# A change to a kernel

A Trainium2 kernel in raw Bass. Each change is traced through the code before it is run; then its result is given, and at the end why.

## The inputs

The reference program's inputs, by name, type and shape:

~~~text
x: float32 [16, 64, 128]
ctx_1024: float32 [16, 64, 128]
L0_attn_Wqkv: float32 [384, 128]
L0_attn_bqkv: float32 [384]
L0_attn_Wo: float32 [128, 128]
L0_attn_bo: float32 [128]
L0_xattn_wq: float32 [128, 128]
L0_xattn_wk: float32 [128, 128]
L0_xattn_wv: float32 [128, 128]
L0_xattn_wo: float32 [128, 128]
L0_ffn_gate_w: float32 [8, 128]
L0_ffn_w_up: float32 [8, 256, 128]
L0_ffn_w_down: float32 [8, 128, 256]
L0_ffn_expert_bias: float32 [8]
~~~

## The kernel

This version passes the check below.

~~~python
from contextlib import ExitStack
import concourse.bass as bass
from concourse import mybir
ALU = mybir.AluOpType
ACT = mybir.ActivationFunctionType
F32 = mybir.dt.float32
BF16 = mybir.dt.bfloat16
U32 = mybir.dt.uint32
F32R = mybir.dt.float32r
AX = mybir.AxisListType
P = 128
D = 128
B, L = 16, 64
TILES = B * L // P
CHUNKS = TILES // 2
J, HD = 16, 8
QUAD = 4
GROUPS = 8
PAIRS = GROUPS // 2
S = 64
NB = 4
NF = 32
TOP = 4
EXPERTS, HIDDEN = 8, 256
EPS = 1e-5
SCALE = float(HD) ** -0.5
HIGH = 0xFFFFF000
W_K, W_V, W_O2, W_Q, W_O, W_GATE = 0, 128, 256, 384, 512, 640
R_BQKV, R_BO, R_EBIAS, R_LEN = 0, 384, 512, 520
C_ID = 0
C_ODD = 128
C_POW = C_ODD + 2
C_FWD = C_POW + 2
C_INV = C_FWD + D
C_REL = C_INV + 3 * NB * L
C_HEAD = C_REL + 8
C_IOTA = C_HEAD + J
C_LEN = C_IOTA + 8
SLOTS = {
    "cdft": (7.36, 11.02, 19.21, 22.15),
    "cproj": (10.93, 19.62, 19.76, 28.54),
    "st1": (-2.86, 5.79, 14.36, 21.8),
    "nm1": (0.66, 6.88, 15.87, 23.14),
    "xt": (1.79, 8.04, 16.95, 24.45),
    "qkv": (2.52, 8.96, 17.9, 25.12),
    "ft": (2.82, 9.91, 18.67, 26.21),
    "fv": (3.49, 10.36, 19.06, 26.54),
    "score": (6.08, 12.16, 21.11, 28.43),
    "exp": (6.8, 13.25, 23.07, 29.92),
    "flip": (8.28, 14.93, 25.34, 30.94),
    "vtr": (12.46, 19.52, 27.68, 35.9),
    "pv": (17.82, 22.22, 29.91, 37.43),
    "vt2": (18.81, 22.68, 31.45, 38.93),
    "wo": (19.74, 24.09, 32.52, 39.56),
    "st2": (20.09, 24.32, 36.07, 40.45),
    "nm2": (21.2, 25, 36.44, 43.31),
    "dft": (22.26, 26.25, 37.27, 44.39),
    "qp": (22.43, 26.77, 37.91, 44.78),
    "corr": (23.46, 28.08, 39.54, 45.88),
    "g": (25.95, 30.17, 41.8, 48.67),
    "ov": (26.79, 30.91, 43.32, 49.82),
    "y2": (27.28, 32.12, 44.4, 50.52),
    "st3": (28.98, 33.65, 45.19, 50.86),
    "nm3": (29.8, 34.36, 45.37, 53.19),
    "xt3": (30.92, 36.35, 47.52, 54.75),
    "gate": (31.42, 37.17, 47.81, 55.24),
    "wt": (32.76, 38.36, 50.02, 57.56),
    "wb": (33.11, 38.87, 50.85, 62.05),
}
PARTS = {"qkv": 2, "ft": 2, "fv": 2, "score": QUAD, "exp": QUAD, "flip": QUAD, "vtr": 2, "wb": EXPERTS // 2, "wsplit": EXPERTS // 2}
PART_STEP = {"qkv": 0.98, "ft": 0.9, "score": 1.11, "vtr": 0.88, "exp": 0.99, "flip": 0.99, "wb": 0.91, "fv": 1.26, "wsplit": 0.05}
UNIT = {"up": 0.71, "sq": 1.79, "down": 3.07}
UNIT_START = (33.1, 42.71, 51.17, 71.52)
UNIT_STEP = (0.91, 0.61, 0.64, 0.1)
CHUNK_END = {"acc": 3.93, "fin": 8.36}
WSPLIT = 17.11
def steps():
    found = [(WSPLIT + PART_STEP["wsplit"] * part, "wsplit", 0, part) for part in range(PARTS["wsplit"])]
    for name, slots in SLOTS.items():
        for a in range(CHUNKS):
            for part in range(PARTS.get(name, 1)):
                found.append((slots[a] + PART_STEP.get(name, 1) * part, name, a, part))
    for a in range(CHUNKS):
        for e in range(EXPERTS):
            for name, slot in UNIT.items():
                found.append((UNIT_START[a] + UNIT_STEP[a] * e + slot, name, EXPERTS * a + e, 0))
        for name, slot in CHUNK_END.items():
            found.append((UNIT_START[a] + UNIT_STEP[a] * (EXPERTS - 1) + slot, name, a, 0))
    found.sort(key=lambda x: round(x[0], 4))
    return [x[1:] for x in found]
STEPS = steps()
RING = 7
TURN = ("xt", "cdft", "cproj", "vtr", "vt2", "dft", "g", "ov", "xt3", "gate", "wt", "wb")
WORK = ("qkv", "pv", "wo", "qp", "corr", "y2", "fin")
def numbered(names):
    return {step: n for n, step in enumerate(x for x in STEPS if x[0] in names)}
def decoder_layer(nc, x, ctxt, w_qkv, w_mid, w_up, w_down, rows, consts, sel, idb, out):
    with ExitStack() as ctx:
        def sb(name, shape, dt=F32):
            return ctx.enter_context(nc.sbuf_tensor(name, shape, dt))
        def sem(name):
            return ctx.enter_context(nc.semaphore(name))
        x_sb = sb("x_sb", [P, TILES, D])
        c_sb = sb("c_sb", [P, TILES, D])
        x12 = sb("x12", [P, TILES, D])
        xn = sb("xn", [P, TILES, D])
        stat = sb("stat", [P, 3 * CHUNKS, 2, 6])
        mv = sb("mv", [P, 3 * CHUNKS, 2, 2])
        rstd = sb("rstd", [P, 3 * CHUNKS, 2])
        xt = sb("xt", [P, 2, 2 * P])
        wqkv_sb = sb("wqkv_sb", [P, 3 * D])
        wmid_sb = sb("wmid_sb", [P, W_GATE + EXPERTS])
        wup_sb = sb("wup_sb", [P, EXPERTS, HIDDEN])
        whi = sb("whi", [P, EXPERTS, HIDDEN], F32R)
        wlo = sb("wlo", [P, EXPERTS, HIDDEN], F32R)
        wdn_sb = sb("wdn_sb", [P, EXPERTS, 2, D])
        row_sb = sb("row_sb", [P, R_LEN])
        con = sb("con", [P, C_LEN])
        identb = sb("identb", [P, P], BF16)
        selb = sb("selb", [3 * EXPERTS, EXPERTS, P], BF16)
        nat = sb("nat", [P, 2, 3, J, 32])
        vrow = sb("vrow", [P, 2, D])
        feat = sb("feat", [P, 3, 2, 2, GROUPS, S])
        negm = sb("negm", [P, CHUNKS, QUAD, GROUPS])
        praw = sb("praw", [P, QUAD, GROUPS * S])
        prob = sb("prob", [P, 2, QUAD, PAIRS, P])
        vkey = sb("vkey", [P, 2, 2, PAIRS, P])
        onat = sb("onat", [P, J, 32])
        rden = sb("rden", [P, J, 2])
        vals = sb("vals", [P, 2, 2, D])
        valsT = sb("valsT", [P, 2, 2 * P])
        cx = sb("cx", [P, 2, 4 * P])
        kv = sb("kv", [P, CHUNKS, 4 * P])
        qf = sb("qf", [P, 2, 2 * P])
        prod = sb("prod", [P, 2, 4, D])
        topv = sb("topv", [P, CHUNKS, NB, 8])
        topi = sb("topi", [P, CHUNKS, NB, 8], U32)
        topr = sb("topr", [P, CHUNKS, NB, 8], U32)
        dif = sb("dif", [P, CHUNKS, NB, TOP])
        ex = sb("ex", [P, CHUNKS, NB, TOP])
        exs = sb("exs", [P, CHUNKS, NB])
        exr = sb("exr", [P, CHUNKS, NB])
        wgt = sb("wgt", [P, CHUNKS, NB, TOP])
        hit = sb("hit", [P, NB, 8, TOP])
        w8 = sb("w8", [P, CHUNKS, NB, 8])
        mix = sb("mix", [P, 2, NB, J, 8])
        mixT = sb("mixT", [P, NB, D])
        ovT = sb("ovT", [P, 2, NB, HD, J // 2])
        xn3T = sb("xn3T", [P, 2, 2 * P])
        xtop = sb("xtop", [P, 2, 2 * P], U32)
        xhi = sb("xhi", [P, 2, 2 * P], F32R)
        xlo = sb("xlo", [P, 2, 2 * P], F32R)
        eg = sb("eg", [P, CHUNKS, 2, EXPERTS])
        eg1 = sb("eg1", [P, CHUNKS, 2, EXPERTS])
        gate = sb("gate", [P, CHUNKS, 2, EXPERTS])
        biased = sb("biased", [P, CHUNKS, 2, EXPERTS])
        bestv = sb("bestv", [P, CHUNKS, 2, 8])
        besti = sb("besti", [P, CHUNKS, 2, 8], U32)
        pick = sb("pick", [P, CHUNKS, 2, EXPERTS, 2])
        picked = sb("picked", [P, CHUNKS, 2, EXPERTS])
        wtok = sb("wtok", [P, CHUNKS, 2, EXPERTS])
        rest = sb("rest", [P, CHUNKS, 2, 2, EXPERTS])
        wparts = sb("wparts", [P, CHUNKS, 2, 3 * EXPERTS], BF16)
        wT = sb("wT", [3 * EXPERTS, 2, 2 * P], BF16)
        wb_sb = sb("wb_sb", [P, 2, EXPERTS, 2 * P])
        wtop = wb_sb[:, 1].bitcast(U32)
        rel = sb("rel", [P, 2, 4 * P])
        hid = sb("hid", [P, 3, 4 * P])
        accT = sb("accT", [P, 2 * P])
        fin = x_sb
        ps = ctx.enter_context(nc.psum_tensor("ps", [P, 8, 512], F32))
        acc_ps = ps[:, RING, :]
        turn_at, work_at, ring_at = numbered(TURN), numbered(WORK), numbered(TURN + WORK + ("score", "flip", "up"))
        def psum(name, a, part=0):
            return ps[:, ring_at[(name, a, part)] % RING, :]
        ld_x0, ld_x = sem("ld_x0"), sem("ld_x")
        ld_c = sem("ld_c")
        ld_id, ld_con, ld_wqkv, ld_mid, ld_up, ld_dn, ld_row, ld_sel = (
            sem(n) for n in ("ld_id", "ld_con", "ld_wqkv", "ld_mid", "ld_up", "ld_dn", "ld_row", "ld_sel"))
        zeroed = sem("zeroed")
        xb_ready = sem("xb_ready")
        stats_ready = sem("stats_ready")
        agg = sem("agg")
        veps_ready = sem("veps_ready")
        rstd_ready = sem("rstd_ready")
        norm_ready = sem("norm_ready")
        turn_full = sem("turn_full")
        turn_free = sem("turn_free")
        work_full = sem("work_full")
        work_free = sem("work_free")
        score_full = sem("score_full")
        score_free = sem("score_free")
        max_ready = sem("max_ready")
        exp_ready = sem("exp_ready")
        flip_full = sem("flip_full")
        flip_free = sem("flip_free")
        vnat_ready = sem("vnat_ready")
        nat_ready = sem("nat_ready")
        qkt_ready = sem("qkt_ready")
        vt_ready = sem("vt_ready")
        rden_ready = sem("rden_ready")
        vals_ready = sem("vals_ready")
        prod_ready = sem("prod_ready")
        prodc_ready = sem("prodc_ready")
        top_val = sem("top_val")
        dif_ready = sem("dif_ready")
        ex_ready = sem("ex_ready")
        tk = sem("tk")
        w8_ready = sem("w8_ready")
        mix_ready = sem("mix_ready")
        best_ready = sem("best_ready")
        split_ready = sem("split_ready")
        z_full = sem("z_full")
        z_free = sem("z_free")
        hid_ready = sem("hid_ready")
        down_done = sem("down_done")
        acct_ready = sem("acct_ready")
        wtop_ready, whi_ready, wlo_ready = sem("wtop_ready"), sem("whi_ready"), sem("wlo_ready")
        xtop_ready, xhi_ready, xlo_ready = sem("xtop_ready"), sem("xhi_ready"), sem("xlo_ready")
        stored = sem("stored")
        ident = con[:, C_ID:C_ID + P]
        block = ctx.enter_context(nc.Block())
        @block.sync
        def _(sp):
            xv = x.rearrange("(t p) d -> p t d", p=P)
            ov = out.rearrange("(t p) d -> p t d", p=P)
            cv = ctxt.rearrange("(t p) d -> p t d", p=P)
            sp.dma_start(x_sb[:, 0:2, :], xv[:, 0:2, :]).then_inc(ld_x0, 16)
            sp.dma_start(wqkv_sb[:], w_qkv).then_inc(ld_wqkv, 16)
            sp.dma_start(c_sb[:], cv).then_inc(ld_c, 16)
            sp.dma_start(x_sb[:, 2:TILES, :], xv[:, 2:TILES, :]).then_inc(ld_x, 16)
            sp.dma_start(wup_sb[:].rearrange("p e h -> p (e h)"), w_up).then_inc(ld_up, 16)
            sp.dma_start(wdn_sb[:].rearrange("p e c n -> p (e c n)"), w_down).then_inc(ld_dn, 16)
            sp.dma_start(selb[:].rearrange("k e p -> k (e p)"), sel).then_inc(ld_sel, 16)
            sp.dma_start(identb[:], idb).then_inc(ld_sel, 16)
            for name, a, part in STEPS:
                if name == "fin":
                    sp.wait_ge(work_free, work_at[("fin", a, 0)] + 1)
                    sp.dma_start(ov[:, 2 * a:2 * a + 2, :], fin[:, 2 * a:2 * a + 2, :]).then_inc(stored, 16)
            sp.wait_ge(stored, 16 * CHUNKS)
        @block.gpsimd
        def _(pool):
            nc.gpsimd.memset(nat[:], 0.0).then_inc(zeroed, 1)
            pool.wait_ge(zeroed, 1)
            pool.wait_ge(ld_id, 16)
            parity = con[:, C_ODD:C_ODD + 2].unsqueeze(1)
            for t in range(2):
                nc.gpsimd.tensor_copy(nat[:, t, 2, :, 2 * HD:2 * HD + 2], parity.broadcast_to([P, J, 2])).then_inc(zeroed, 1)
            def rsqrt(n):
                pool.wait_ge(stats_ready, 2 * (n + 1))
                if n == 0:
                    pool.wait_ge(ld_id, 16)
                nc.gpsimd.tensor_scalar(rstd[:, n, :], mv[:, n, :, 1], EPS, None, ALU.add).then_inc(veps_ready, 1)
                pool.wait_ge(veps_ready, n + 1)
                nc.gpsimd.tensor_tensor(rstd[:, n, :], rstd[:, n, :], con[:, C_POW:C_POW + 2], ALU.pow).then_inc(rstd_ready, 1)
            norms = 0
            for name, a, part in STEPS:
                if name in ("st1", "st2", "st3"):
                    rsqrt(norms)
                    norms += 1
                if name == "score" and a == 0 and part == 0:
                    pool.wait_ge(ld_row, 16)
                    pool.wait_ge(ld_x, 16)
                    nc.gpsimd.tensor_tensor(x12[:], x_sb[:], row_sb[:, R_BO:R_BO + D].unsqueeze(1).broadcast_to([P, TILES, D]),
                                            ALU.add).then_inc(xb_ready, 1)
                if name == "qkv":
                    t = part
                    pool.wait_ge(work_free, work_at[("qkv", a, t)] + 1)
                    if a:
                        pool.wait_ge(vt_ready, 2 * (a - 1) + t + 1)
                    nc.gpsimd.tensor_tensor(
                        nat[:, t, 2, :, 0:2 * HD].rearrange("p j (g d) -> p j g d", d=HD),
                        vrow[:, t].rearrange("p (j d) -> p j d", d=HD).unsqueeze(2).broadcast_to([P, J, 2, HD]),
                        parity.unsqueeze(3).broadcast_to([P, J, 2, HD]), ALU.mult).then_inc(vnat_ready, 1)
                if name == "wsplit":
                    two = slice(2 * part, 2 * part + 2)
                    pool.wait_ge(wtop_ready, part + 1)
                    nc.gpsimd.tensor_tensor(wlo[:, two], wup_sb[:, two], wtop[:, two].bitcast(F32), ALU.subtract).then_inc(wlo_ready, 1)
                if name == "xt3":
                    pool.wait_ge(xtop_ready, a + 1)
                    if a >= 2:
                        pool.wait_ge(z_full, EXPERTS * (a - 1))
                    nc.gpsimd.tensor_copy(xhi[:, a % 2, :], xtop[:, a % 2, :].bitcast(F32)).then_inc(xhi_ready, 1)
                    nc.gpsimd.tensor_tensor(xlo[:, a % 2, :], xn3T[:, a % 2, :], xtop[:, a % 2, :].bitcast(F32),
                                            ALU.subtract).then_inc(xlo_ready, 1)
                if name == "corr":
                    pool.wait_ge(w8_ready, a + 1)
                    if a >= 2:
                        pool.wait_ge(turn_full, turn_at[("g", a - 2, 0)] + 1)
                    for b in range(NB):
                        nc.gpsimd.tensor_tensor(
                            mix[:, a % 2, b], w8[:, a, b, :].unsqueeze(1).broadcast_to([P, J, 8]),
                            con[:, C_HEAD:C_HEAD + J].unsqueeze(2).broadcast_to([P, J, 8]), ALU.mult).then_inc(mix_ready, 1)
        @block.scalar
        def _(act):
            act.dma_start(con[:, 0:C_FWD], consts[:, 0:C_FWD]).then_inc(ld_id, 16)
            act.dma_start(row_sb[:], rows.partition_broadcast(P)).then_inc(ld_row, 16)
            act.dma_start(con[:, C_FWD:C_LEN], consts[:, C_FWD:C_LEN]).then_inc(ld_con, 16)
            act.dma_start(wmid_sb[:], w_mid).then_inc(ld_mid, 16)
            def turn(step, dst, src):
                act.wait_ge(turn_full, turn_at[step] + 1)
                nc.scalar.copy(dst, src).then_inc(turn_free, 1)
            for step in STEPS:
                name, a, part = step
                turn_ps = psum(*step) if name in TURN else None
                if name == "xt":
                    if a >= 2:
                        act.wait_ge(work_full, work_at[("qkv", a - 2, 1)] + 1)
                    turn(step, xt[:, a % 2, :], turn_ps[:, 0:2 * P])
                if name == "cdft":
                    if a >= 2:
                        act.wait_ge(turn_full, turn_at[("cproj", a - 2, 0)] + 1)
                    turn(step, cx[:, a % 2, :], turn_ps)
                if name == "cproj":
                    turn(step, kv[:, a, :], turn_ps)
                if name == "vtr":
                    if a >= 2:
                        act.wait_ge(work_full, work_at[("pv", a - 2, 0)] + 1)
                    turn(step, vkey[:, a % 2, part], turn_ps.rearrange("p (i n) -> p i n", n=P))
                if name == "exp":
                    act.wait_ge(score_free, QUAD * a + part + 1)
                    nc.scalar.activation(praw[:, part], praw[:, part], ACT.Exp, scale=SCALE).then_inc(exp_ready, 1)
                if name == "flip":
                    act.wait_ge(flip_full, QUAD * a + part + 1)
                    if a >= 2:
                        act.wait_ge(work_full, work_at[("pv", a - 2, 0)] + 1)
                    nc.scalar.copy(prob[:, a % 2, part], psum(*step).rearrange("p (i n) -> p i n", n=P)).then_inc(flip_free, 1)
                if name == "vt2":
                    if a >= 2:
                        act.wait_ge(work_full, work_at[("wo", a - 2, 0)] + 1)
                    act.wait_ge(turn_full, turn_at[step] + 1)
                    for t in range(2):
                        for g in range(2):
                            last = nc.scalar.copy(
                                valsT[:, a % 2, P * t:P * (t + 1)].rearrange("p (c g r) -> p c g r", g=2, r=4)[:, :, g],
                                turn_ps[:, P * g:P * (g + 1)].rearrange("p (q t c) -> p t q c", q=QUAD, t=2)[:, t].rearrange(
                                    "p q (i r) -> p q i r", r=4))
                    last.then_inc(turn_free, 1)
                if name == "dft":
                    if a >= 2:
                        act.wait_ge(work_full, work_at[("qp", a - 2, 0)] + 1)
                    turn(step, qf[:, a % 2, :], turn_ps[:, 0:2 * P])
                if name == "corr":
                    act.wait_ge(dif_ready, a + 1)
                    nc.scalar.activation(ex[:, a], dif[:, a], ACT.Exp).then_inc(ex_ready, 1)
                if name == "g":
                    if a >= 1:
                        act.wait_ge(turn_full, turn_at[("ov", a - 1, 0)] + 1)
                    turn(step, mixT[:], turn_ps.rearrange("p (b n) -> p b n", n=D))
                if name == "ov":
                    if a >= 2:
                        act.wait_ge(work_full, work_at[("y2", a - 2, 0)] + 1)
                    turn(step, ovT[:, a % 2].rearrange("p b d h -> p b h d"),
                         turn_ps[:, 0:NB * L].rearrange("p (b h d) -> p b h d", b=NB, d=HD))
                if name == "xt3":
                    if a >= 2:
                        act.wait_ge(turn_full, turn_at[("gate", a - 2, 0)] + 1)
                        act.wait_ge(xlo_ready, a - 1)
                    turn(step, xn3T[:, a % 2, :], turn_ps[:, 0:2 * P])
                if name == "gate":
                    act.wait_ge(turn_full, turn_at[step] + 1)
                    nc.scalar.activation(eg[:, a].rearrange("p t e -> p (t e)"), turn_ps[:, 0:2 * EXPERTS], ACT.Exp,
                                         scale=-1.0).then_inc(turn_free, 1)
                if name == "wt":
                    if a >= 2:
                        act.wait_ge(turn_full, turn_at[("wb", a - 2, EXPERTS // 2 - 1)] + 1)
                    turn(step, wT[:, a % 2, :], turn_ps.bitcast(BF16)[0:3 * EXPERTS, 0:2 * P])
                if name == "wsplit":
                    two = slice(2 * part, 2 * part + 2)
                    act.wait_ge(wtop_ready, part + 1)
                    nc.scalar.copy(whi[:, two], wtop[:, two].bitcast(F32)).then_inc(whi_ready, 1)
                if name == "wb":
                    if a == 1:
                        act.wait_ge(whi_ready, EXPERTS // 2)
                        act.wait_ge(wlo_ready, EXPERTS // 2)
                    if a >= 2:
                        act.wait_ge(z_free, EXPERTS * (a - 2) + 2 * part + 2)
                    turn(step, wb_sb[:, a % 2, 2 * part:2 * part + 2, :], turn_ps.rearrange("p (e t) -> p e t", e=2))
                if name == "sq":
                    act.wait_ge(z_free, a + 1)
                    if a >= 3:
                        act.wait_ge(down_done, a - 2)
                    nc.scalar.activation(hid[:, a % 3, :], rel[:, a % 2, :], ACT.Square).then_inc(hid_ready, 1)
                if name == "acc":
                    act.wait_ge(down_done, EXPERTS * (a + 1))
                    if a:
                        act.wait_ge(work_full, work_at[("fin", a - 1, 0)] + 1)
                    nc.scalar.copy(accT[:], acc_ps[:, 0:2 * P]).then_inc(acct_ready, 1)
        @block.vector
        def _(dve):
            chain = [0]
            def link(ins):
                chain[0] += 1
                ins.then_inc(tk, 1)
                dve.wait_ge(tk, chain[0])
            def stats(n, src, a):
                for t in range(2):
                    nc.vector.bn_stats(stat[:, n, t, :], src[:, 2 * a + t, :]).then_inc(agg, 1)
                for t in range(2):
                    dve.wait_ge(agg, 2 * n + t + 1)
                    nc.vector.bn_aggr(mv[:, n, t, :], stat[:, n, t, :]).then_inc(stats_ready, 1)
            def normalise(n, dst, src, a):
                dve.wait_ge(rstd_ready, n + 1)
                dve.wait_ge(stats_ready, 2 * (n + 1))
                for t in range(2):
                    nc.vector.tensor_scalar(dst[:, 2 * a + t, :], src[:, 2 * a + t, :], mv[:, n, t, 0:1], rstd[:, n, t:t + 1],
                                            ALU.subtract, ALU.mult).then_inc(norm_ready, 1)
            def work(name, a, part=0):
                use = work_at[(name, a, part)]
                dve.wait_ge(work_full, use + 1)
                return psum(name, a, part)
            norm_no = {}
            for name, a, part in STEPS:
                if name in ("st1", "st2", "st3"):
                    if name == "st1":
                        dve.wait_ge(ld_x if a else ld_x0, 16)
                    norm_no[(name[2], a)] = len(norm_no)
                    stats(norm_no[(name[2], a)], {"1": x_sb, "2": x12, "3": x12}[name[2]], a)
                if name == "nm1":
                    normalise(norm_no[("1", a)], xn, x_sb, a)
                if name == "qkv":
                    t = part
                    if a == 0:
                        dve.wait_ge(zeroed, 3)
                        dve.wait_ge(ld_row, 16)
                    if a > 0:
                        dve.wait_ge(qkt_ready, 4 * (a - 1) + 2 * (t + 1))
                    bias = row_sb[:, R_BQKV:R_BQKV + 3 * D].rearrange("p (c d) -> p c d", d=HD)
                    proj = work(name, a, t)[:, 0:3 * D].rearrange("p (c d) -> p c d", d=HD)
                    nc.vector.tensor_tensor(nat[:, t, 0:2, :, 0:HD].rearrange("p c j d -> p (c j) d"),
                                            proj[:, 0:2 * J], bias[:, 0:2 * J], ALU.add).then_inc(nat_ready, 1)
                    if a > 0:
                        dve.wait_ge(vnat_ready, 2 * (a - 1) + t + 1)
                    nc.vector.tensor_tensor(vrow[:, t].rearrange("p (j d) -> p j d", d=HD), proj[:, 2 * J:3 * J],
                                            bias[:, 2 * J:3 * J], ALU.add).then_inc(work_free, 1)
                if name == "ft":
                    t = part
                    dve.wait_ge(nat_ready, 2 * a + t + 1)
                    if a >= 2:
                        dve.wait_ge(score_full, QUAD * (a - 1))
                    for c in range(2):
                        nc.vector.transpose(feat[:, c, a % 2, t].rearrange("p h (j r) -> p j h r", j=J),
                                            nat[:, t, c, :, :]).then_inc(qkt_ready, 1)
                if name == "fv":
                    t = part
                    dve.wait_ge(vnat_ready, 2 * a + t + 1)
                    if a >= 2:
                        dve.wait_ge(turn_full, turn_at[("vtr", a - 2, 1)] + 1)
                    nc.vector.transpose(feat[:, 2, a % 2, t].rearrange("p h (j r) -> p j h r", j=J),
                                        nat[:, t, 2, :, :]).then_inc(vt_ready, 1)
                if name == "score":
                    dve.wait_ge(score_full, QUAD * a + part + 1)
                    if a:
                        dve.wait_ge(flip_full, QUAD * (a - 1) + part + 1)
                    s_ps = psum(name, a, part).rearrange("p (h s) -> p h s", s=S)
                    nc.vector.tensor_reduce(negm[:, a, part, :], s_ps, AX.X, ALU.max, negate=True).then_inc(max_ready, 1)
                    dve.wait_ge(max_ready, QUAD * a + part + 1)
                    nc.vector.tensor_tensor(praw[:, part].rearrange("p (h s) -> p h s", s=S), s_ps,
                                            negm[:, a, part, :].unsqueeze(2).broadcast_to([P, GROUPS, S]),
                                            ALU.add).then_inc(score_free, 1)
                if name == "pv":
                    if a:
                        dve.wait_ge(vals_ready, 2 * a)
                    nc.vector.transpose(onat[:], work(name, a).rearrange("p (h j r) -> p j h r", h=GROUPS, j=J)).then_inc(work_free, 1)
                    dve.wait_ge(work_free, work_at[(name, a, 0)] + 1)
                    nc.vector.reciprocal(rden[:], onat[:, :, 2 * HD:2 * HD + 2]).then_inc(rden_ready, 1)
                    dve.wait_ge(rden_ready, a + 1)
                    if a >= 2:
                        dve.wait_ge(turn_full, turn_at[("vt2", a - 2, 0)] + 1)
                    for g in range(2):
                        nc.vector.tensor_tensor(
                            vals[:, a % 2, g].rearrange("p (j d) -> p j d", d=HD), onat[:, :, HD * g:HD * (g + 1)],
                            rden[:, :, g:g + 1].broadcast_to([P, J, HD]), ALU.mult).then_inc(vals_ready, 1)
                if name == "wo":
                    if a == 0:
                        dve.wait_ge(xb_ready, 1)
                    both = x12[:, 2 * a:2 * a + 2, :]
                    nc.vector.tensor_tensor(both, work(name, a)[:, 0:2 * D].rearrange("p (t n) -> p t n", n=D), both,
                                            ALU.add).then_inc(work_free, 1)
                    dve.wait_ge(work_free, work_at[(name, a, 0)] + 1)
                if name == "nm2":
                    dve.wait_ge(turn_full, turn_at[("xt", a, 0)] + 1)
                    normalise(norm_no[("2", a)], xn, x12, a)
                if name == "qp":
                    if a >= 2:
                        dve.wait_ge(work_full, work_at[("corr", a - 2, 0)] + 1)
                    dve.wait_ge(turn_free, turn_at[("cproj", a, 0)] + 1)
                    spec = work(name, a)
                    nc.vector.tensor_tensor(prod[:, a % 2, 0:2, :], spec[:, 0:2 * D].rearrange("p (i c) -> p i c", c=D),
                                            kv[:, a, 0:2 * D].rearrange("p (i c) -> p i c", c=D), ALU.mult).then_inc(prod_ready, 1)
                    nc.vector.tensor_tensor(prod[:, a % 2, 3, :], spec[:, 0:D], kv[:, a, D:2 * D], ALU.mult).then_inc(prodc_ready, 1)
                    nc.vector.tensor_tensor(prod[:, a % 2, 2, :], spec[:, D:2 * D], kv[:, a, 0:D], ALU.mult).then_inc(work_free, 1)
                    dve.wait_ge(prodc_ready, 2 * a + 1)
                    dve.wait_ge(work_free, work_at[(name, a, 0)] + 1)
                    nc.vector.tensor_tensor(prod[:, a % 2, 2, :], prod[:, a % 2, 2, :], prod[:, a % 2, 3, :],
                                            ALU.subtract).then_inc(prodc_ready, 1)
                if name == "corr":
                    corr = work(name, a)[:, 0:NB * L].rearrange("p (b s) -> p b s", s=L)
                    for b in range(NB):
                        nc.vector.max(topv[:, a, b, :], corr[:, b, :]).then_inc(top_val, 1)
                    for b in range(NB):
                        dve.wait_ge(top_val, NB * a + b + 1)
                        last = nc.vector.max_index(topi[:, a, b, :], topv[:, a, b, :], corr[:, b, :])
                    last.then_inc(work_free, 1)
                    dve.wait_ge(work_free, work_at[(name, a, 0)] + 1)
                    nc.vector.tensor_tensor(dif[:, a], topv[:, a, :, 0:TOP], topv[:, a, :, 0:1].broadcast_to([P, NB, TOP]),
                                            ALU.subtract).then_inc(dif_ready, 1)
                    if a:
                        dve.wait_ge(w8_ready, a)
                    link(nc.vector.tensor_single_scalar(topr[:, a], topi[:, a], HD - 1, ALU.bitwise_and))
                    if a == 0:
                        dve.wait_ge(ld_con, 16)
                    link(nc.vector.tensor_tensor(
                        hit[:], topr[:, a, :, 0:TOP].unsqueeze(2).broadcast_to([P, NB, 8, TOP]),
                        con[:, C_REL:C_REL + 8].unsqueeze(1).unsqueeze(3).broadcast_to([P, NB, 8, TOP]), ALU.is_equal))
                    dve.wait_ge(ex_ready, a + 1)
                    link(nc.vector.tensor_reduce(exs[:, a], ex[:, a], AX.X, ALU.add))
                    link(nc.vector.reciprocal(exr[:, a], exs[:, a]))
                    link(nc.vector.tensor_tensor(wgt[:, a], ex[:, a], exr[:, a].unsqueeze(2).broadcast_to([P, NB, TOP]), ALU.mult))
                    link(nc.vector.tensor_tensor(hit[:], hit[:], wgt[:, a].unsqueeze(2).broadcast_to([P, NB, 8, TOP]), ALU.mult))
                    nc.vector.tensor_reduce(w8[:, a], hit[:], AX.X, ALU.add).then_inc(w8_ready, 1)
                if name == "y2":
                    dve.wait_ge(work_free, work_at[("wo", a, 0)] + 1)
                    nc.vector.tensor_tensor(x12[:, 2 * a:2 * a + 2, :], work(name, a)[:, 0:2 * D].rearrange("p (t n) -> p t n", n=D),
                                            x12[:, 2 * a:2 * a + 2, :], ALU.add).then_inc(work_free, 1)
                    dve.wait_ge(work_free, work_at[(name, a, 0)] + 1)
                if name == "nm3":
                    dve.wait_ge(turn_full, turn_at[("dft", a, 0)] + 1)
                    normalise(norm_no[("3", a)], xn, x12, a)
                if name == "xt3":
                    dve.wait_ge(turn_free, turn_at[(name, a, 0)] + 1)
                    if a >= 2:
                        dve.wait_ge(xhi_ready, a - 1)
                        dve.wait_ge(xlo_ready, a - 1)
                    nc.vector.tensor_single_scalar(xtop[:, a % 2, :], xn3T[:, a % 2, :].bitcast(U32), HIGH,
                                                   ALU.bitwise_and).then_inc(xtop_ready, 1)
                if name == "wsplit":
                    two = slice(2 * part, 2 * part + 2)
                    dve.wait_ge(ld_up, 16)
                    nc.vector.tensor_single_scalar(wtop[:, two], wup_sb[:, two].bitcast(U32), HIGH, ALU.bitwise_and).then_inc(wtop_ready, 1)
                if name == "gate":
                    dve.wait_ge(turn_free, turn_at[(name, a, 0)] + 1)
                    link(nc.vector.tensor_scalar(eg1[:, a], eg[:, a], 1.0, None, ALU.add))
                    link(nc.vector.reciprocal(gate[:, a], eg1[:, a]))
                    link(nc.vector.tensor_tensor(biased[:, a], gate[:, a],
                                                 row_sb[:, R_EBIAS:R_EBIAS + EXPERTS].unsqueeze(1).broadcast_to([P, 2, EXPERTS]), ALU.add))
                    for t in range(2):
                        nc.vector.max(bestv[:, a, t], biased[:, a, t]).then_inc(best_ready, 1)
                    for t in range(2):
                        dve.wait_ge(best_ready, 2 * a + t + 1)
                        last = nc.vector.max_index(besti[:, a, t], bestv[:, a, t], biased[:, a, t])
                    link(last)
                    link(nc.vector.tensor_tensor(
                        pick[:, a], besti[:, a, :, 0:2].unsqueeze(2).broadcast_to([P, 2, EXPERTS, 2]),
                        con[:, C_IOTA:C_IOTA + 8].unsqueeze(1).unsqueeze(3).broadcast_to([P, 2, EXPERTS, 2]), ALU.is_equal))
                    link(nc.vector.tensor_reduce(picked[:, a], pick[:, a], AX.X, ALU.add))
                    link(nc.vector.tensor_tensor(wtok[:, a], picked[:, a], gate[:, a], ALU.mult))
                    part = [wparts[:, a, :, EXPERTS * i:EXPERTS * (i + 1)] for i in range(3)]
                    link(nc.vector.tensor_copy(part[0], wtok[:, a]))
                    link(nc.vector.tensor_tensor(rest[:, a, 0], wtok[:, a], part[0], ALU.subtract))
                    link(nc.vector.tensor_copy(part[1], rest[:, a, 0]))
                    link(nc.vector.tensor_tensor(rest[:, a, 1], rest[:, a, 0], part[1], ALU.subtract))
                    nc.vector.tensor_copy(part[2], rest[:, a, 1]).then_inc(split_ready, 1)
                if name == "up":
                    c, e = divmod(a, EXPERTS)
                    dve.wait_ge(turn_free, turn_at[("wb", c, e // 2)] + 1)
                    dve.wait_ge(z_full, a + 1)
                    if a >= 2:
                        dve.wait_ge(hid_ready, a - 1)
                    w_bc = wb_sb[:, (a // EXPERTS) % 2, a % EXPERTS, :].unsqueeze(1).broadcast_to([P, 2, 2 * P])
                    nc.vector.scalar_tensor_tensor(rel[:, a % 2, :].rearrange("p (c t) -> p c t", c=2),
                                                   psum(name, a).rearrange("p (c t) -> p c t", c=2), 0.0, w_bc, ALU.max,
                                                   ALU.mult).then_inc(z_free, 1)
                if name == "fin":
                    nc.vector.tensor_tensor(fin[:, 2 * a:2 * a + 2, :], work(name, a)[:, 0:2 * P].rearrange("p (t n) -> p t n", n=D),
                                            x12[:, 2 * a:2 * a + 2, :], ALU.add).then_inc(work_free, 1)
        @block.tensor
        def _(pe):
            def bank(name, a, part=0):
                use = ring_at[(name, a, part)]
                if use >= RING:
                    last = ring_order[use - RING]
                    was, c, r = last
                    if was in TURN:
                        pe.wait_ge(turn_free, turn_at[last] + 1)
                    elif was in WORK:
                        pe.wait_ge(work_free, work_at[last] + 1)
                    elif was == "score":
                        pe.wait_ge(score_free, QUAD * c + r + 1)
                    elif was == "flip":
                        pe.wait_ge(flip_free, QUAD * c + r + 1)
                    else:
                        pe.wait_ge(z_free, c + 1)
                return psum(name, a, part)
            def turned(name, a):
                pe.wait_ge(turn_free, turn_at[(name, a, 0)] + 1)
            mm = nc.tensor.matmul
            ring_order = list(ring_at)
            norm_no = {}
            for name, a, part in STEPS:
                if name in ("nm1", "nm2", "nm3"):
                    norm_no[(name, a)] = len(norm_no) + 1
                if name in ("xt", "xt3"):
                    if name == "xt" and a == 0:
                        pe.wait_ge(ld_id, 16)
                    pe.wait_ge(norm_ready, 2 * norm_no[("nm1" if name == "xt" else "nm3", a)])
                    ps_t = bank(name, a)
                    for t in range(2):
                        last = nc.tensor.transpose(ps_t[:, P * t:P * (t + 1)], xn[:, 2 * a + t, :], ident)
                    last.then_inc(turn_full, 1)
                if name == "qkv":
                    if a == 0:
                        pe.wait_ge(ld_wqkv, 16)
                    turned("xt", a)
                    mm(bank(name, a, part)[:, 0:3 * D], xt[:, a % 2, P * part:P * (part + 1)], wqkv_sb[:], start=True,
                       stop=True).then_inc(work_full, 1)
                if name == "cdft":
                    if a == 0:
                        pe.wait_ge(ld_id, 16)
                        pe.wait_ge(ld_c, 16)
                        pe.wait_ge(ld_con, 16)
                    ps_t = bank(name, a)
                    spec = ps_t[:, 0:2 * P].rearrange("p (i t f) -> p i t f", i=2, t=2)
                    for t in range(2):
                        mm(spec[:, :, t, :], c_sb[:, 2 * a + t, :], con[:, C_FWD:C_FWD + 2 * 2 * NF].rearrange("p (i f) -> p i f", i=2),
                           start=True, stop=True)
                        last = nc.tensor.transpose(ps_t[:, 2 * P + P * t:2 * P + P * (t + 1)], c_sb[:, 2 * a + t, :], ident)
                    last.then_inc(turn_full, 1)
                if name == "cproj":
                    if a == 0:
                        pe.wait_ge(ld_mid, 16)
                    turned("cdft", a)
                    ps_s = bank(name, a)
                    for i in range(2):
                        mm(ps_s[:, D * i:D * (i + 1)], cx[:, a % 2, P * i:P * (i + 1)], wmid_sb[:, W_K:W_K + D], start=True, stop=True)
                    mm(ps_s[:, 2 * P:4 * P], wmid_sb[:, W_V:W_V + D], cx[:, a % 2, 2 * P:4 * P], start=True,
                       stop=True).then_inc(turn_full, 1)
                if name == "score":
                    if part == 0:
                        pe.wait_ge(qkt_ready, 4 * (a + 1))
                    s_ps, q = bank(name, a, part), 32 * part
                    for h in range(GROUPS):
                        for g in range(2):
                            cols = slice(S * g, S * (g + 1))
                            last = mm(s_ps[cols, S * h:S * (h + 1)], feat[q:q + HD, 0, a % 2, g, h, :],
                                      feat[q:q + HD, 1, a % 2, g, h, :], start=True, stop=True)
                    last.then_inc(score_full, 1)
                if name == "flip":
                    pe.wait_ge(exp_ready, QUAD * a + part + 1)
                    t_ps = bank(name, a, part)
                    for i in range(PAIRS):
                        last = nc.tensor.transpose(t_ps[:, P * i:P * (i + 1)], praw[:, part, P * i:P * (i + 1)], ident)
                    last.then_inc(flip_full, 1)
                if name == "vtr":
                    if part == 0:
                        pe.wait_ge(vt_ready, 2 * (a + 1))
                    ps_s = bank(name, a, part)
                    for i in range(PAIRS):
                        last = nc.tensor.transpose(ps_s[:, P * i:P * (i + 1)],
                                                   feat[:, 2, a % 2, part, 2 * i:2 * i + 2, :].rearrange("p h s -> p (h s)"), ident)
                    last.then_inc(turn_full, 1)
                if name == "pv":
                    pe.wait_ge(turn_free, turn_at[("vtr", a, 1)] + 1)
                    o_ps = bank(name, a)
                    for r in range(QUAD):
                        pe.wait_ge(flip_free, QUAD * a + r + 1)
                        for t in range(2):
                            for i in range(PAIRS):
                                last = mm(o_ps[32 * r:32 * r + 32, S * (PAIRS * t + i):S * (PAIRS * t + i + 1)],
                                          vkey[:, a % 2, t, i, 32 * r:32 * r + 32], prob[:, a % 2, r, i, S * t:S * (t + 1)],
                                          start=True, stop=True)
                    last.then_inc(work_full, 1)
                if name == "vt2":
                    pe.wait_ge(vals_ready, 2 * (a + 1))
                    ps_t = bank(name, a)
                    for t in range(2):
                        last = nc.tensor.transpose(ps_t[:, P * t:P * (t + 1)], vals[:, a % 2, t, :], ident)
                    last.then_inc(turn_full, 1)
                if name == "wo":
                    turned("vt2", a)
                    y_ps = bank(name, a)
                    for t in range(2):
                        last = mm(y_ps[:, D * t:D * (t + 1)], valsT[:, a % 2, P * t:P * (t + 1)], wmid_sb[:, W_O:W_O + D],
                                  start=True, stop=True)
                    last.then_inc(work_full, 1)
                if name == "dft":
                    pe.wait_ge(norm_ready, 2 * norm_no[("nm2", a)])
                    ps_t = bank(name, a)
                    spec = ps_t[:, 0:2 * P].rearrange("p (i t f) -> p i t f", i=2, t=2)
                    for t in range(2):
                        last = mm(spec[:, :, t, :], xn[:, 2 * a + t, :],
                                  con[:, C_FWD:C_FWD + 2 * 2 * NF].rearrange("p (i f) -> p i f", i=2), start=True, stop=True)
                    last.then_inc(turn_full, 1)
                if name == "qp":
                    turned("dft", a)
                    q_ps = bank(name, a)
                    for i in range(2):
                        last = mm(q_ps[:, D * i:D * (i + 1)], qf[:, a % 2, P * i:P * (i + 1)], wmid_sb[:, W_Q:W_Q + D],
                                  start=True, stop=True)
                    last.then_inc(work_full, 1)
                if name == "corr":
                    pe.wait_ge(prod_ready, a + 1)
                    pe.wait_ge(prodc_ready, 2 * (a + 1))
                    c_ps = bank(name, a)
                    for i in range(3):
                        last = mm(c_ps[:, 0:NB * L], prod[:, a % 2, i, :], con[:, C_INV + NB * L * i:C_INV + NB * L * (i + 1)],
                                  start=(i == 0), stop=(i == 2))
                    last.then_inc(work_full, 1)
                if name == "g":
                    ps_t = bank(name, a)
                    for b in range(NB):
                        pe.wait_ge(mix_ready, NB * a + b + 1)
                        last = nc.tensor.transpose(ps_t[:, D * b:D * (b + 1)], mix[:, a % 2, b].rearrange("p h e -> p (h e)"), ident)
                    last.then_inc(turn_full, 1)
                if name == "ov":
                    turned("g", a)
                    ps_t = bank(name, a)
                    for b in range(NB):
                        for odd in range(2):
                            last = mm(ps_t[L * odd:L * (odd + 1), L * b:L * (b + 1)], kv[:, a, 2 * P + L * b:2 * P + L * (b + 1)],
                                      mixT[:, b, :].rearrange("p (h o d) -> p o h d", o=2, d=HD)[:, odd], start=True, stop=True)
                    last.then_inc(turn_full, 1)
                if name == "y2":
                    turned("ov", a)
                    y_ps = bank(name, a)
                    for t in range(2):
                        last = mm(y_ps[:, D * t:D * (t + 1)], ovT[:, a % 2, 2 * t:2 * t + 2].rearrange("p b d h -> p (b d h)"),
                                  wmid_sb[:, W_O2:W_O2 + D], start=True, stop=True)
                    last.then_inc(work_full, 1)
                if name == "gate":
                    turned("xt3", a)
                    ps_t = bank(name, a)
                    for t in range(2):
                        last = mm(ps_t[:, EXPERTS * t:EXPERTS * (t + 1)], xn3T[:, a % 2, P * t:P * (t + 1)],
                                  wmid_sb[:, W_GATE:W_GATE + EXPERTS], start=True, stop=True)
                    last.then_inc(turn_full, 1)
                if name == "wt":
                    pe.wait_ge(split_ready, a + 1)
                    ps_t = bank(name, a).bitcast(BF16)
                    if a == 0:
                        pe.wait_ge(ld_sel, 32)
                    for t in range(2):
                        last = nc.tensor.transpose(ps_t[0:3 * EXPERTS, P * t:P * (t + 1)], wparts[:, a, t, :], identb[:])
                    last.then_inc(turn_full, 1)
                if name == "wb":
                    turned("wt", a)
                    ps_t = bank(name, a, part)
                    for i in range(2):
                        last = mm(ps_t[:, 2 * P * i:2 * P * (i + 1)], selb[:, 2 * part + i, :], wT[:, a % 2, :],
                                  start=True, stop=True)
                    last.then_inc(turn_full, 1)
                if name == "up":
                    c, e = divmod(a, EXPERTS)
                    if e == 0:
                        pe.wait_ge(xhi_ready, c + 1)
                        pe.wait_ge(xlo_ready, c + 1)
                    if c == 0:
                        pe.wait_ge(whi_ready, e // 2 + 1)
                        pe.wait_ge(wlo_ready, e // 2 + 1)
                    z_ps = bank(name, a)
                    for half in range(2):
                        for i, (w, r) in enumerate(((whi, xhi), (whi, xlo), (wlo, xhi))):
                            last = mm(z_ps[:, 2 * P * half:2 * P * (half + 1)], w[:, e, P * half:P * (half + 1)], r[:, c % 2, :],
                                      start=(i == 0), stop=(i == 2))
                    last.then_inc(z_full, 1)
                if name == "down":
                    c, e = divmod(a, EXPERTS)
                    if a == 0:
                        pe.wait_ge(ld_dn, 16)
                    if c and e == 0:
                        pe.wait_ge(acct_ready, c)
                    pe.wait_ge(hid_ready, a + 1)
                    for half in range(2):
                        last = mm(acc_ps[:, 0:2 * P], wdn_sb[:, e, half, :], hid[:, a % 3, 2 * P * half:2 * P * (half + 1)],
                                  start=(e == 0 and half == 0), stop=(e == EXPERTS - 1 and half == 1))
                    last.then_inc(down_done, 1)
                if name == "fin":
                    pe.wait_ge(acct_ready, a + 1)
                    f_ps = bank(name, a)
                    for t in range(2):
                        last = nc.tensor.transpose(f_ps[:, P * t:P * (t + 1)], accT[:, P * t:P * (t + 1)], ident)
                    last.then_inc(work_full, 1)
def constants():
    import numpy as np
    con = np.zeros((P, C_LEN), np.float64)
    con[:, C_ID:C_ID + P] = np.eye(P)
    con[:, C_ODD] = np.arange(P) // 4 % 2 == 0
    con[:, C_ODD + 1] = np.arange(P) // 4 % 2 == 1
    l, f = np.arange(L), np.arange(NF)
    ang = 2 * np.pi * np.outer(l, f) / L
    alt = np.where(l % 2 == 0, 1.0, -1.0)
    re, im = np.cos(ang), -np.sin(ang)
    im[:, 0] = alt
    for b in range(2):
        con[L * b:L * (b + 1), C_FWD + NF * b:C_FWD + NF * (b + 1)] = re
        con[L * b:L * (b + 1), C_FWD + 2 * NF + NF * b:C_FWD + 2 * NF + NF * (b + 1)] = im
    wre = 2 * np.cos(ang).T / L
    wre[0] = 1.0 / L
    wim = wre.copy()
    wim[0] = alt / L
    wx = -2 * np.sin(ang).T / L
    for b in range(NB):
        for i, w in enumerate((wre, wim, wx)):
            con[NF * b:NF * (b + 1), C_INV + NB * L * i + L * b:C_INV + NB * L * i + L * (b + 1)] = w
    c = np.arange(P)
    con[:, C_REL:C_REL + 8] = (c[:, None] - np.arange(8)) % 8
    con[:, C_HEAD:C_HEAD + J] = c[:, None] // HD == np.arange(J)
    con[:, C_IOTA:C_IOTA + 8] = np.arange(8)
    con[:, C_POW:C_POW + 2] = -0.5
    sel = np.zeros((3, EXPERTS, EXPERTS, P), np.float32)
    for e in range(EXPERTS):
        sel[:, e, e, :] = 1
    return con.astype(np.float32), sel.reshape(3 * EXPERTS, EXPERTS * P).astype(np.dtype("bfloat16"))
def kernel(x, ctx_1024, L0_attn_Wqkv, L0_attn_bqkv, L0_attn_Wo, L0_attn_bo, L0_xattn_wq, L0_xattn_wk, L0_xattn_wv,
           L0_xattn_wo, L0_ffn_gate_w, L0_ffn_w_up, L0_ffn_w_down, L0_ffn_expert_bias):
    import numpy as np
    import concourse.bacc as bacc
    from concourse.bass_utils import run_bass_kernel_spmd
    def regroup(w):
        return w.reshape(J, 3, HD, -1).transpose(1, 0, 2, 3).reshape(3 * D, -1)
    wq, wk, wv, wo = (np.asarray(w) for w in (L0_xattn_wq, L0_xattn_wk, L0_xattn_wv, L0_xattn_wo))
    con, sel = constants()
    arrays = {
        "x": np.asarray(x).reshape(B * L, D),
        "ctxt": np.asarray(ctx_1024).reshape(B * L, D),
        "w_qkv": regroup(np.asarray(L0_attn_Wqkv)).T,
        "w_mid": np.concatenate([wk, wv, wo, wq, np.asarray(L0_attn_Wo).T, np.asarray(L0_ffn_gate_w).T], axis=1),
        "w_up": np.asarray(L0_ffn_w_up).transpose(2, 0, 1).reshape(P, EXPERTS * HIDDEN),
        "w_down": np.asarray(L0_ffn_w_down).reshape(EXPERTS, D, 2, P).transpose(3, 0, 2, 1).reshape(P, EXPERTS * 2 * D),
        "rows": np.concatenate([regroup(np.asarray(L0_attn_bqkv)[:, None])[:, 0], np.asarray(L0_attn_bo),
                                np.asarray(L0_ffn_expert_bias)]),
        "consts": con,
        "sel": sel,
        "idb": np.eye(P).astype(np.dtype("bfloat16")),
    }
    nc = bacc.Bacc("TRN2", target_bir_lowering=False, num_devices=1)
    args = {}
    for name, a in arrays.items():
        arrays[name] = a = np.ascontiguousarray(a)
        args[name] = nc.dram_tensor(name, a.shape, mybir.dt.from_np(a.dtype), kind="ExternalInput").ap()
    out = nc.dram_tensor("out", (B * L, D), F32, kind="ExternalOutput").ap()
    decoder_layer(nc, out=out, **args)
    got = run_bass_kernel_spmd(nc, [arrays], core_ids=[0])
    return got.results[0]["out"].reshape(B, L, D)
~~~

## The check

Each version is built for the chip and then run in the instruction-level simulator with its race detector on. The run must end, and the outputs must be finite and agree with the reference within bounds. A version can fail by a data race, a semaphore race, a deadlock, NaN or inf, wrong values, a read of memory that it has not written, or a refusal by the build. The simulator fills memory that was never written with NaN and refuses most reads of bytes that still belong to an earlier tile.

## Change 1, to the kernel above

~~~diff
--- before.py
+++ after.py
@@ -46,6 +46,7 @@
     "ft": (2.82, 9.91, 18.67, 26.21),
     "fv": (3.49, 10.36, 19.06, 26.54),
     "score": (6.08, 12.16, 21.11, 28.43),
+    "smax": (6.09, 12.17, 21.12, 28.44),
     "exp": (6.8, 13.25, 23.07, 29.92),
     "flip": (8.28, 14.93, 25.34, 30.94),
     "vtr": (12.46, 19.52, 27.68, 35.9),
@@ -67,8 +68,8 @@
     "wt": (32.76, 38.36, 50.02, 57.56),
     "wb": (33.11, 38.87, 50.85, 62.05),
 }
-PARTS = {"qkv": 2, "ft": 2, "fv": 2, "score": QUAD, "exp": QUAD, "flip": QUAD, "vtr": 2, "wb": EXPERTS // 2, "wsplit": EXPERTS // 2}
-PART_STEP = {"qkv": 0.98, "ft": 0.9, "score": 1.11, "vtr": 0.88, "exp": 0.99, "flip": 0.99, "wb": 0.91, "fv": 1.26, "wsplit": 0.05}
+PARTS = {"qkv": 2, "ft": 2, "fv": 2, "score": QUAD, "smax": QUAD, "exp": QUAD, "flip": QUAD, "vtr": 2, "wb": EXPERTS // 2, "wsplit": EXPERTS // 2}
+PART_STEP = {"qkv": 0.98, "ft": 0.9, "score": 0.001, "smax": 1.11, "vtr": 0.88, "exp": 0.99, "flip": 0.99, "wb": 0.91, "fv": 1.26, "wsplit": 0.05}
 UNIT = {"up": 0.71, "sq": 1.79, "down": 3.07}
 UNIT_START = (33.1, 42.71, 51.17, 71.52)
 UNIT_STEP = (0.91, 0.61, 0.64, 0.1)
@@ -448,11 +449,11 @@
                         dve.wait_ge(turn_full, turn_at[("vtr", a - 2, 1)] + 1)
                     nc.vector.transpose(feat[:, 2, a % 2, t].rearrange("p h (j r) -> p j h r", j=J),
                                         nat[:, t, 2, :, :]).then_inc(vt_ready, 1)
-                if name == "score":
+                if name == "smax":
                     dve.wait_ge(score_full, QUAD * a + part + 1)
                     if a:
                         dve.wait_ge(flip_full, QUAD * (a - 1) + part + 1)
-                    s_ps = psum(name, a, part).rearrange("p (h s) -> p h s", s=S)
+                    s_ps = psum("score", a, part).rearrange("p (h s) -> p h s", s=S)
                     nc.vector.tensor_reduce(negm[:, a, part, :], s_ps, AX.X, ALU.max, negate=True).then_inc(max_ready, 1)
                     dve.wait_ge(max_ready, QUAD * a + part + 1)
                     nc.vector.tensor_tensor(praw[:, part].rearrange("p (h s) -> p h s", s=S), s_ps,
@@ -635,16 +636,17 @@
                         mm(ps_s[:, D * i:D * (i + 1)], cx[:, a % 2, P * i:P * (i + 1)], wmid_sb[:, W_K:W_K + D], start=True, stop=True)
                     mm(ps_s[:, 2 * P:4 * P], wmid_sb[:, W_V:W_V + D], cx[:, a % 2, 2 * P:4 * P], start=True,
                        stop=True).then_inc(turn_full, 1)
-                if name == "score":
-                    if part == 0:
-                        pe.wait_ge(qkt_ready, 4 * (a + 1))
-                    s_ps, q = bank(name, a, part), 32 * part
+                if name == "score" and part == 0:
+                    pe.wait_ge(qkt_ready, 4 * (a + 1))
+                    quads = [bank(name, a, r) for r in range(QUAD)]
                     for h in range(GROUPS):
-                        for g in range(2):
-                            cols = slice(S * g, S * (g + 1))
-                            last = mm(s_ps[cols, S * h:S * (h + 1)], feat[q:q + HD, 0, a % 2, g, h, :],
-                                      feat[q:q + HD, 1, a % 2, g, h, :], start=True, stop=True)
-                    last.then_inc(score_full, 1)
+                        for r in range(QUAD):
+                            q = 32 * r
+                            for g in range(2):
+                                last = mm(quads[r][S * g:S * (g + 1), S * h:S * (h + 1)], feat[q:q + HD, 0, a % 2, g, h, :],
+                                          feat[q:q + HD, 1, a % 2, g, h, :], start=True, stop=True)
+                            if h == GROUPS - 1:
+                                last.then_inc(score_full, 1)
                 if name == "flip":
                     pe.wait_ge(exp_ready, QUAD * a + part + 1)
                     t_ps = bank(name, a, part)
@@ -662,10 +664,10 @@
                 if name == "pv":
                     pe.wait_ge(turn_free, turn_at[("vtr", a, 1)] + 1)
                     o_ps = bank(name, a)
-                    for r in range(QUAD):
-                        pe.wait_ge(flip_free, QUAD * a + r + 1)
-                        for t in range(2):
-                            for i in range(PAIRS):
+                    pe.wait_ge(flip_free, QUAD * (a + 1))
+                    for t in range(2):
+                        for i in range(PAIRS):
+                            for r in range(QUAD):
                                 last = mm(o_ps[32 * r:32 * r + 32, S * (PAIRS * t + i):S * (PAIRS * t + i + 1)],
                                           vkey[:, a % 2, t, i, 32 * r:32 * r + 32], prob[:, a % 2, r, i, S * t:S * (t + 1)],
                                           start=True, stop=True)
~~~

### Trace

1. The hunks in order.
 - `SLOTS` gains `"smax"` at (6.09, 12.17, 21.12, 28.44).
 - `PARTS` gains `smax: QUAD`. `PART_STEP["score"]` falls from 1.11 to 0.001, and `smax` takes 1.11. This changes the order of `STEPS`, and with it `ring_at` and the PSUM bank of some steps.
 - The vector block runs its score work under `smax`, with `psum("score", a, part)`. It touches `negm`, `praw`, `max_ready` and `score_free`.
 - The tensor block runs all four score parts at part 0. It takes four banks in `quads` and nests h, r, g. It touches `feat` and `score_full`.
 - `pv` waits once for `flip_free >= QUAD * (a + 1)` and then loops t, i, r. It touches `vkey`, `prob` and one bank.

2. Names. Is `smax` in the ring? `numbered(TURN + WORK + ("score", "flip", "up"))` omits it, so it owns no bank. The vector read uses `ring_at[("score", a, part)]`, and that key still exists for all four parts because `PARTS["score"]` is still 4. The gpsimd test `name == "score" and a == 0 and part == 0` still matches once, so `x12` is still written.

3. Score matmuls. The count of increments is four per chunk, one per r, issued at h = 7 in the order r = 0, 1, 2, 3. The Trainium skill, "TensorE: Matmul & The Clock Gate", states that matmuls complete in program order. When `score_full` reaches 4a + r + 1, every matmul of part r (the earlier h included) is therefore done. The `ft` wait `score_full >= QUAD * (a - 1)` still covers the last reader of `feat` two chunks back.
 - Do two row tiles share a PSUM bank? Part r reads partitions 32r to 32r + 7 and writes its own bank. The four parts have consecutive ring numbers, as no other ring step lies inside a 0.003 window, so their banks are four different ones of seven. That closes.

4. `pv`. For chunk 0 the wait is `flip_free >= 4`, met by `flip` part 3 at 11.25, well before 17.82. Chunk 1 needs 8, from `flip` at 17.90, before 22.22. Chunk 2 needs 12, from 28.31, before 29.91. Chunk 3 needs 16, from 30.94 + 2.97 = 33.91, before 37.43. Every output piece has its own columns and quadrant and is a single start/stop matmul, so the new order changes no sum. It closes.

5. Ring, chunk 0. Order: 0 xt0, 1 and 2 qkv0, 3 to 6 score0, 7 cdft0, 8 xt1, 9 flip(0,0), 10 qkv(1,0), 11 flip(0,1), 12 qkv(1,1), 13 flip(0,2), 14 cproj0, 15 cdft1, 16 flip(0,3).
 - Bank waits look back seven. Entries 10, 11, 12 and 13 (8.96, 9.27, 9.94, 10.26) wait for score parts 0 to 3.
 - Those are freed by `smax` at 6.09, 7.20, 8.31 and 9.42. Each free stands earlier in the common order than its waiter, so nothing cycles.

6. Ring, chunk 1. 17 to 20 score1, 21 and 22 vtr0, 23 flip(1,0), 24 flip(1,1), 25 flip(1,2), 26 xt2, 27 pv0.
 - The four score banks wait for entries 10 to 13, all consumed by 10.26, so taking four at once at 12.16 is possible.
 - Entries 24 to 27 (15.92, 16.91, 16.95, 17.82) wait for `smax` at 12.17, 13.28, 14.39 and 15.50. Closed.

7. Ring, chunk 2. Continuing: 28 qkv(2,0), 29 flip(1,3), 30 vt2 of chunk 0, 31 qkv(2,1), 32 cdft2, 33 vtr(1,0), 34 cproj1, 35 wo0, 36 cproj2, 37 vtr(1,1), 38 to 41 score2 at 21.110 to 21.113.
 - The score banks wait for 31 to 34, all earlier.
 - After them: 42 cdft3 (22.15), 43 pv1 (22.22), 44 dft0 (22.26), 45 qp0 (22.43), 46 vt2 of chunk 1 (22.68), 47 corr0 (23.46), 48 wo1 (24.09).
 - 45 waits for part 0, freed at 21.12. 46 waits for part 1, freed at 22.23. 47 waits for part 2, freed at 21.12 + 2.22 = 23.34. All three are in order.
 - 48 waits for entry 41, score part 3. Its `smax` is at 21.12 + 3.33 = 24.45, later than 24.09.

8. Does that reversal form a cycle? For `wo` with a = 1, `bank` finds `ring_order[48 - 7] = ("score", 2, 3)` and runs `pe.wait_ge(score_free, QUAD * c + r + 1)`, which is 12. The matmuls that raise `work_full` for this `wo` follow that wait on the same queue.
 - On the vector queue, the `wo` step of chunk 1 comes at 24.09 and calls `work(name, a)`, which runs `dve.wait_ge(work_full, use + 1)`. Only that PE instruction brings the count to this value, as `work_full` is raised once per WORK step in the same order.
 - The twelfth `score_free` increment sits in `smax` (2, 3) at 24.45, behind this wait.
 - PE waits for DVE, and DVE waits for PE. No other engine increments `score_free` or `work_full`.

9. Is the old order free of it? Formerly part 3 of chunk 2 was itself a ring step at 21.11 + 3.33 = 24.44, after `wo` at 24.09. That `wo` then could not reuse the bank of a later step. Early allocation of all four banks, with frees kept 1.11 apart, is what creates the reversal.

10. Could a missed entry rescue it? The interval from 21.113 to 24.09 was checked against all slots. Entries `st2`, `nm2`, `fv`, `exp` and `smax` take no bank, and the next ring step, xt of chunk 3, is at 24.45. `wo` is exactly the seventh after score part 3.

11. Remaining places. `praw` is still protected by `flip_full >= QUAD * (a - 1) + part + 1`, and `exp` still waits for `score_free`. Chunk 3's score banks (63 to 66) wait for qp1, ov0, y2 of chunk 0 and flip(2,2), all at 27.32 or before, though the run does not get there.

12. Weighing. The bank orders, increments and reads traced up to 24.09 hold, with no race found before the stall. The wait of PE's `wo` for `score_free >= 12` against DVE's wait for that same `wo` is a closed cycle on every schedule. The forecast is a deadlock in chunk 1's `wo`.

Verdict before the run: it deadlocks (chance of passing: 3 in 100).

### Result

The version deadlocked.

~~~text
DeadlockException: Deadlock detected!
simulate(): machine quiescent with 22 timeline(s) still parked — deadlock:
  core 0 I-130: parked on SemWait { wait: SyncWait { sync_type: semaphore, id: 113, ant_name: Some("stats_ready"), wait_mode: sem_ge_imm, wait_value: Some(12), wait_reg: None }, receive_overhead_ns: 35 }
  core 0 I-1797: parked on SemWait { wait: SyncWait { sync_type: semaphore, id: 123, ant_name: Some("score_free"), wait_mode: sem_ge_imm, wait_value: Some(12), wait_reg: None }, receive_overhead_ns: 29 }
  core 0 I-291: parked on SemWait { wait: SyncWait { sync_type: semaphore, id: 118, ant_name: Some("turn_full"), wait_mode: sem_ge_imm, wait_value: Some(18), wait_reg: None }, receive_overhead_ns: 8 }
  core 0 I-61: parked on SemWait { wait: SyncWait { sync_type: semaphore, id: 121, ant_name: Some("work_free"), wait_mode: sem_ge_imm, wait_value: Some(28), wait_reg: None }, receive_overhead_ns: 0 }
  core 0 I-809: parked on SemWait { wait: SyncWait { sync_type: semaphore, id: 120, ant_name: Some("work_full"), wait_mode: sem_ge_imm, wait_value: Some(12), wait_reg: None }, receive_overhead_ns: 7 }
[cut]
~~~

## Trying a fix

Step 8 found it: `score_free` 12 parks PE in chunk 1's `wo`; `work_full` 12 parks DVE. The same slip follows: `flip` (3,0) at 30.94 needs `smax` (3,3) at 31.77, behind DVE's `gate` at 31.42. Spacing `smax` by 0.8 frees both banks in time.

~~~diff
--- before.py
+++ after.py
@@ -70,5 +70,5 @@
 }
 PARTS = {"qkv": 2, "ft": 2, "fv": 2, "score": QUAD, "smax": QUAD, "exp": QUAD, "flip": QUAD, "vtr": 2, "wb": EXPERTS // 2, "wsplit": EXPERTS // 2}
-PART_STEP = {"qkv": 0.98, "ft": 0.9, "score": 0.001, "smax": 1.11, "vtr": 0.88, "exp": 0.99, "flip": 0.99, "wb": 0.91, "fv": 1.26, "wsplit": 0.05}
+PART_STEP = {"qkv": 0.98, "ft": 0.9, "score": 0.001, "smax": 0.8, "vtr": 0.88, "exp": 0.99, "flip": 0.99, "wb": 0.91, "fv": 1.26, "wsplit": 0.05}
 UNIT = {"up": 0.71, "sq": 1.79, "down": 3.07}
 UNIT_START = (33.1, 42.71, 51.17, 71.52)
~~~

The last `smax` of chunk 2 moves to 23.52, before `wo` at 24.09, and that of chunk 3 to 30.84, before `flip` at 30.94. Ring numbers stay as they are, since `smax` owns no bank. Every `flip_full` that an earlier `smax` needs still precedes it; the tightest is `flip` (2,3) at 28.31. The remaining risk is an ordering that the later `smax` steps gave another engine by accident; none was found. Chance of passing: 92 in 100.

The patched version passed the check.

The run confirms that the one spacing cures the deadlock: it ended and its outputs passed, though it was not run on a chip. Nothing of the change is given up, since four banks are still taken at once and no wait is added. The second cycle, at `flip` (3,0), was counted from the code and never run alone. The margin there is thin, 30.84 against 30.94, but these are places on the list, so only their order counts; no further place to mend shows.

## Why change 1 failed

The deciding rule is in the code: every engine walks `STEPS` in order and `bank` looks back `RING` = 7 entries, so where the step that frees a bank follows its next taker on that list, the run hangs if the freeing engine waits, before that free, for the taker or for anything behind it on PE's queue. Before the change the parts entered the ring 1.11 apart, the last of chunk 2 at 24.44, so `wo` at 24.09 never met its bank. A chip would hang too; the Trainium skill, "Debugging Trainium Hangs", lists unsatisfiable semaphore waits as a cause.

The trace in hindsight. The forecast was right. Step 8 decided it, on the ring count of step 7, and both hold on a recount. Step 10 is partly false in "Entries `st2`, `nm2`, `fv`, `exp` and `smax`": between 21.113 and 24.09 no `st2` or `fv` falls, while `st1` (21.8) and `nm1` (23.14) of chunk 3 do. None of these takes a bank, so the count stands. Step 11 checks only what chunk 3's score banks wait for, not who waits for them. `flip` (3,0) is entry 73 and needs entry 66, score part 3, so a second cycle stood there that the failing run never reached. The patched version frees that bank at 30.84, before the flip. No step rests on left-out lines.

To carry over. When a change takes several banks of a shared ring earlier but leaves their frees in place, check for every taken bank, in every chunk, that its free comes before the step one ring length later on the common list. Where it comes after, check that the free depends, directly or through another queue, on nothing that stands behind that step's wait for the bank.
